# A change to a kernel

A Trainium2 kernel in raw Bass. Each change is traced through the code before it is run; then its result is given, and at the end why.

## The inputs

From the reference program:

~~~python
kernel_name = 'mk_adaln_d2_jaxref_r4_17a8da'
~~~

The reference program's inputs, by name, type and shape:

~~~text
L0_attn_x: float32 [4, 1024, 256]
L0_attn_Wq: float32 [256, 256]
L0_attn_bq: float32 [256]
L0_attn_Wk: float32 [256, 256]
L0_attn_bk: float32 [256]
L0_attn_Wv: float32 [256, 256]
L0_attn_bv: float32 [256]
L0_attn_Wo: float32 [256, 256]
L0_attn_bo: float32 [256]
L0_ffn_gamma_light: float32 [256]
L0_ffn_wq_light: float32 [256, 512]
L0_ffn_wkv_light: float32 [256, 1024]
L0_ffn_wo_light: float32 [512, 256]
L0_ffn_q_routing_token: float32 [256]
L0_ffn_kv_routing_token: float32 [256]
L0_ffn_gamma_heavy: float32 [256]
L0_ffn_wq_heavy: float32 [256, 512]
L0_ffn_wkv_heavy: float32 [1024, 256]
L0_ffn_wo_heavy: float32 [512, 256]
L0_c: float32 [4, 256]
L0_wmod: float32 [256, 1536]
L1_attn_time_decay: float32 [256]
L1_attn_time_mix_k: float32 [256]
L1_attn_time_mix_v: float32 [256]
L1_attn_time_mix_r: float32 [256]
L1_attn_Wk: float32 [256, 256]
L1_attn_Wv: float32 [256, 256]
L1_attn_Wr: float32 [256, 256]
L1_attn_Wo: float32 [256, 256]
L1_ffn_wqkv: float32 [2, 256, 1536]
L1_ffn_q_scale: float32 [2, 64]
L1_ffn_k_scale: float32 [2, 64]
L1_ffn_wo: float32 [2, 512, 256]
L1_ffn_ln_g: float32 [2, 256]
L1_ffn_ln_b: float32 [2, 256]
L1_ffn_w1: float32 [2, 256, 1364]
L1_ffn_b1: float32 [2, 1364]
L1_ffn_w2: float32 [2, 682, 256]
L1_ffn_b2: float32 [2, 256]
L1_c: float32 [4, 256]
L1_wmod: float32 [256, 1536]
~~~

## The kernel

This version passes the check below. Parts that the changes do not touch are left out, as marked.

~~~python
from contextlib import ExitStack
import numpy as np
import concourse.bass as bass
from concourse import mybir
F32 = mybir.dt.float32
BF16 = mybir.dt.bfloat16
I32 = mybir.dt.int32
ACT = mybir.ActivationFunctionType
ALU = mybir.AluOpType
AX_X = mybir.AxisListType.X
P = 128
B, T, D = 4, 1024, 256
DK = D // P
TP = T + 1
NB = 512
# ... lines 16 to 20 left out
HEADS, DH = 8, 64
HID = HEADS * DH
HM = HID // P
NQ, NKV, FETCH = 256, 512, 9.0 / 8.0
# ... lines 25 to 34 left out
ONE = 1
def upto(i, per, k):
    return i * per + k
# ... lines 38 to 46 left out
class Scope:
    def __init__(self, nc, ctx, tag):
        self.nc, self.ctx, self.tag, self.sems = nc, ctx, tag, []
    def sb(self, name, shape, dt=F32):
        return self.ctx.enter_context(self.nc.sbuf_tensor(f"{self.tag}_{name}", shape, dt))
    def ps(self, name, shape=(P, 512), dt=F32):
        return self.ctx.enter_context(self.nc.psum_tensor(f"{self.tag}_{name}", list(shape), dt))
# ... lines 54 to 64 left out
def modulation_stage(nc, g, d):
    with ExitStack() as ctx:
# ... lines 67 to 73 left out
        s_load, s_exp, s_c, s_mm, s_v, s_zero = (s.sem(x) for x in ("load", "exp", "c", "mm", "v", "zero"))
        MOD = g["MOD"]
        with nc.Block() as block:
            @block.sync
            def _(sp):
                for l in range(2):
                    sp.dma_start(c[:, l], d["cT"][l].rearrange("(k p) b -> p k b", p=P)).then_inc(s_load, 16)
                    sp.dma_start(w[:, l], d["wmod"][l].rearrange("(k p) n -> p k n", p=P)).then_inc(s_load, 16)
                sp.dma_start(g["X"][:, :, :], d["xT"].rearrange("(k p) n -> p k n", p=P)).then_inc(s_load, 16)
                for name in ("ones", "ident", "blk64", "rot64"):
                    sp.dma_start(g[name][:, :], d[name]).then_inc(s_load, 16)
                sp.wait_ge(s_load, ONE + 16 * 9)
            @block.gpsimd
            def _(pool):
                pool.memset(g["bias"][:, 0:1], LN_EPS).then_inc(s_zero, 1)
                for n, v in enumerate((1.0, 8.0, 16.0)):
                    pool.memset(g["bias"][:, n + 1:n + 2], float(np.log(v)) + 0.5 * LN_SHIFT * LN2).then_inc(s_zero, 1)
                pool.wait_ge(s_zero, ONE + 4)
            @block.scalar
            def _(act):
                act.wait_ge(s_load, ONE + 16 * 9)
                act.activation(e[:, :, :, :], c[:, :, :, :], ACT.Exp, scale=-1.0).then_inc(s_exp, 1)
            @block.tensor
            def _(pe):
                pe.wait_ge(s_c, ONE + 3)
                for l in range(2):
                    for m in range(12):
                        for k in range(DK):
                            ins = pe.matmul(pm[:, l, m, :], w[:, l, k, m * P:(m + 1) * P], c[:, l, k, :],
                                            start=(k == 0), stop=(k == DK - 1))
                ins.then_inc(s_mm, 1)
            @block.vector
            def _(dve):
# ... lines 107 to 117 left out
                sc = v[:, :, 1:5:3, :]
# ... lines 119 to 128 left out
def norm_stage(nc, g, d, tag, layer, which, route=False):
    with ExitStack() as ctx:
        s = Scope(nc, ctx, tag)
        xc, sq, h, hs = (s.sb(n, [P, DK, NB]) for n in ("xc", "sq", "h", "hs"))
        lv, rs, l2, r2 = (s.sb(n, [P, NB]) for n in ("lv", "rs", "l2", "r2"))
        p_mean, p_var, p_nn = s.ps("p_mean"), s.ps("p_var"), s.ps("p_nn")
        s_mean, s_xc, s_sq, s_var, s_rs, s_v, s_a, s_h = (
            s.sem(x) for x in ("mean", "xc", "sq", "var", "rs", "v", "a", "h"))
        s_h2, s_nn, s_n2, s_r2, s_rt, s_st, s_out, s_load, s_y = (
            s.sem(x) for x in ("h2", "nn", "n2", "r2_", "rt", "st", "out", "load", "y"))
        MOD, X, Y = g["MOD"], g["X"], g["Y"]
# ... lines 140 to 149 left out
            def _(sp):
                if route:
                    sp.dma_start(rtok[:, :, :], d["rtok"].rearrange("(k p) r -> p k r", p=P)).then_inc(s_load, 16)
                    for b, c in blocks(sp):
                        i = b * NBLK + c
                        sp.wait_ge(s_st, ONE + i + 1)
                        sp.dma_start(g["s_dram"][bass.ds(2 * b, 2), bass.ds(c * NB, NB)], srow[:, :]).then_inc(s_out, 16)
                    sp.wait_ge(s_out, ONE + 16 * B * NBLK)
# ... lines 158 to 235 left out
def split_stage(nc, g, d):
    with ExitStack() as ctx:
# ... lines 238 to 242 left out
        lv, rs = s.sb("lv", [P, NB]), s.sb("rs", [P, NB])
# ... lines 244 to 252 left out
        X, MOD = g["X"], g["MOD"]
# ... lines 254 to 325 left out
            def _(pool):
                pool.memset(v[:, :, :, A_HD:A_HD + 1], 1.0).then_inc(s_ini, 1)
                pool.memset(v[:, :, :, A_HD + 1:32], 0.0).then_inc(s_ini, 1)
                for b, c, i in blocks(pool):
                    pool.wait_ge(s_c2, ONE + i + 1)
                    pool.wait_ge(s_c3, ONE + i)
                    pool.tensor_tensor(r2[:, :, :], r1[:, :, :], part[:, 1, :, :], ALU.subtract).then_inc(s_r2, 1)
# ... lines 333 to 370 left out
def causal_stage(nc, g, d):
# ... lines 372 to 374 left out
    NT = T // P
    steps = [(n, kt) for n in range(2) for kt in range(4 * n + 4)]
    units = [(t, c, j) for t in range(NT) for c in range(t // 4 + 1) for j in range(4)]
    NS, NU = 4 * len(steps), len(units)
    PER_STEP = -(-NU // (len(steps) - 4))
    SPLIT, TURN = len(steps) - 4, len(steps) - 2
    with ExitStack() as ctx:
# ... lines 382 to 385 left out
        mp, nm, m_r = s.sb("mp", [P, NT, 2, 4]), s.sb("nm", [P, NT, 4]), s.sb("m_r", [P, NT, 4])
        n3 = s.sb("n3", [P, NT, 4, 32], BF16)
        mt = s.sb("mt", [P, T], BF16)
        pt = s.sb("pt", [P, 2, 4, 512])
# ... lines 390 to 394 left out
        p_o, p_m = s.ps("p_o"), s.ps("p_m")
# ... lines 396 to 399 left out
        s_mx = (s_mxa, s_mxb)
# ... lines 401 to 407 left out
        with nc.Block() as block:
            @block.sync
            def _(sp):
                for dst, name in ((mqk, "mqk"), (mkq, "mkq"), (idb, "idb"), (den, "den")):
                    sp.dma_start(dst[:, :], d[name]).then_inc(s_load, 16)
                def load(r, u):
# ... lines 414 to 456 left out
            def _(pe):
# ... lines 458 to 487 left out
                def values(r, u, st, j):
                    n, kt = steps[st]
                    c0 = max(0, kt * P - n * 512)
                    if j == 0 and kt == 0:
                        pe.wait_ge(s_oe, ONE + upto(r, 2, n))
                    pe.wait_ge(s_ex, ONE + upto(r, NS, 4 * st + j + 1))
                    pe.matmul(p_o[32 * j:32 * j + 32, c0:512], vg[u][:, kt, j, :], pt[:, st % 2, j, c0:512],
                              start=(kt == 0), stop=(kt == 4 * n + 3), tile_position=(0, 32 * j)).then_inc(s_pv, 1)
# ... lines 496 to 528 left out
            def _(act):
                act.preload_act_table_set("exp_and_others")
                def body(r, i, u, more):
                    for st, (n, kt) in enumerate(steps):
                        c0 = max(0, kt * P - n * 512)
                        for j in range(4):
                            act.wait_ge(s_st, ONE + upto(r, NS, 4 * st + j + 1))
                            act.wait_ge(s_pv, ONE + upto(r, NS, max(0, 4 * st - 7 + j)))
                            act.activation(pt[:, st % 2, j, c0:512], p_s[j][:, c0:512], ACT.Exp).then_inc(s_ex, 1)
                rounds(act, body)
            @block.vector
            def _(dve):
                dve.wait_ge(s_ini, ONE + 2 + RING)
                def maximum(r, n):
                    t, c, j = units[n]
                    c0, c1 = 512 * c, min((t + 1) * P, 512 * (c + 1))
                    dve.wait_ge(s_s1, ONE + upto(r, NU, n + 1))
                    dve.tensor_reduce(mp[:, t, c, j:j + 1], p_1[n % 2][:, 0:c1 - c0], AX_X, ALU.max).then_inc(s_mx[n % 2], 1)
                def split_maxima(r):
                    link = Chain(dve, s_dv, r, 6)
                    for half in s_mx:
                        dve.wait_ge(half, ONE + upto(r, NU // 2, NU // 2))
# ... lines 551 to 562 left out
                def copy_sums(r, n):
                    dve.wait_ge(s_pv, ONE + upto(r, NS, 16 if n == 0 else NS))
                    dve.wait_ge(s_on, ONE + 2 * r)
                    dve.tensor_copy(osb[:, n, :], p_o[:, :]).then_inc(s_oe, 1)
# ... lines 567 to 592 left out
    with ExitStack() as ctx:
# ... lines 594 to 598 left out
        s_load, s_mm, s_t, s_x = (s.sem(x) for x in ("load", "mm", "t_", "x"))
        X, MOD = g["X"], g["MOD"]
# ... lines 601 to 604 left out
        with nc.Block() as block:
            @block.sync
            def _(sp):
                sp.dma_start(wo[:, :, :], d["wo16"].rearrange("(k p) n -> p k n", p=P)).then_inc(s_load, 16)
                sp.dma_start(bo[:, :], d["bo"]).then_inc(s_load, 16)
            @block.tensor
            def _(pe):
                pe.wait_ge(s_load, ONE + 32)
                for b, c, i in blocks(pe):
                    for n in range(DK):
                        pe.wait_ge(s_t, ONE + upto(i, DK, n))
                        for k in range(A_G):
                            ins = pe.matmul(p_w[n][:, :], wo[:, k, n * P:(n + 1) * P], OA[:, bass.ds(b * A_G + k, 1), bass.ds(c * NB, NB)],
                                            start=(k == 0), stop=(k == A_G - 1))
                        ins.then_inc(s_mm, 1)
            @block.scalar
            def _(act):
                act.wait_ge(s_load, ONE + 32)
                for b, c, i in blocks(act):
                    for n in range(DK):
                        act.wait_ge(s_mm, ONE + upto(i, DK, n + 1))
                        act.wait_ge(s_x, ONE + upto(i, DK, n))
                        act.activation(t_[:, n, :], p_w[n][:, :], ACT.Identity, bias=bo[:, n:n + 1]).then_inc(s_t, 1)
            @block.vector
            def _(dve):
                for b, c, i in blocks(dve):
                    for n in range(DK):
                        dve.wait_ge(s_t, ONE + upto(i, DK, n + 1))
                        x = X[:, n, bass.ds(b * T + c * NB, NB)]
                        dve.scalar_tensor_tensor(x, t_[:, n, :], MOD[:, 0, bass.ds(b, 1), 4 + n], x, ALU.mult,
                                                 ALU.add).then_inc(s_x, 1)
def routing_stage(nc, g, d):
    with ExitStack() as ctx:
        s = Scope(nc, ctx, "ro")
        CH = T // 16
        S, t, e, sc, gt, eq, cs, sel, f, one = (s.sb(n, [P, CH]) for n in "S t e sc gt eq cs sel f one".split())
# ... lines 641 to 643 left out
        mx, u, nm, sm, L, Tt, C, cnt, tk, need = (s.sb(n, [P, 1]) for n in "mx u nm sm L Tt C cnt tk need".split())
        row, row8, rowr = s.sb("row", [1, P]), s.sb("row8", [1, 8]), s.sb("rowr", [1, P])
        slots, fs = s.sb("slots", [8, T]), s.sb("fs", [8, T])
        p_row, p_one, p_t = s.ps("p_row"), s.ps("p_one"), s.ps("p_t")
# ... lines 648 to 651 left out
        with nc.Block() as block:
            @block.sync
            def _(sp):
                sp.dma_start(S[:, :], g["s_dram"].rearrange("r (a c) -> (r a) c", c=CH)).then_inc(s_load, 16)
                for dst, name in ((blk, "blk16"), (low, "low16"), (rc, "rc"), (bits, "bits")):
                    sp.dma_start(dst[:, :], d[name]).then_inc(s_load, 16)
                sp.wait_ge(s_fin, ONE + 1)
                sp.dma_start(g["slot_dram"].rearrange("r (a c) -> (r a) c", c=CH), cs[:, :]).then_inc(s_st, 16)
                sp.dma_start(g["f_dram"].rearrange("r (a c) -> (r a) c", c=CH), f[:, :]).then_inc(s_st, 16)
                sp.wait_ge(s_st, ONE + 32)
                sp.dma_start(slots[:, :], g["slot_dram"]).then_inc(s_ld, 16)
                sp.dma_start(fs[:, :], g["f_dram"]).then_inc(s_ld, 16)
            @block.gpsimd
            def _(pool):
                pool.memset(one[:, :], 1.0).then_inc(s_ini, 1)
                pool.memset(Tt[:, :], 0.0).then_inc(s_ini, 1)
                pool.wait_ge(s_ini, ONE + 2)
            @block.tensor
            def _(pe):
                pe.wait_ge(s_load, ONE + 80)
                pe.wait_ge(s_v, ONE + 1)
                pe.matmul(p_row[0:1, 0:P], mx[:, :], g["ident"][:, :], start=True, stop=True).then_inc(s_pe, 1)
                pe.wait_ge(s_v, ONE + 3)
                pe.wait_ge(s_ini, ONE + 2)
                pe.matmul(p_one[:, 0:1], rowr[:, :], one[0:1, 0:1], start=True, stop=True).then_inc(s_pe, 1)
# ... lines 677 to 695 left out
                ins.then_inc(s_tr, 1)
            @block.scalar
            def _(act):
                act.preload_act_table_set(LN_EXP)
                with act.Fori(0, N_ITERS - 1) as i:
                    act.wait_ge(s_iv, ONE + 3 * i + 2)
                    act.activation(e[:, :], t[:, :], ACT.Exp, bias=nm[:, :], accum_out=sm[:, :]).then_inc(s_ia, 1)
                    act.wait_ge(s_ip, ONE + i + 1)
                    act.activation(L[:, :], p_one[:, 0:1], ACT.Ln).then_inc(s_ia, 1)
                act.wait_ge(s_v, ONE + 6)
                act.activation(sc[:, :], t[:, :], ACT.Exp).then_inc(s_a, 1)
            @block.vector
            def _(dve):
                link = Chain(dve, s_v, 0, 6)
                dve.wait_ge(s_load, ONE + 80)
                dve.wait_ge(s_ini, ONE + 2)
                link(dve.tensor_reduce(mx[:, :], S[:, :], AX_X, ALU.max))
                dve.wait_ge(s_pe, ONE + 1)
# ... lines 714 to 716 left out
                dve.wait_ge(s_pe, ONE + 2)
                link(dve.tensor_copy(mx[:, :], p_one[:, 0:1]))
                link(dve.tensor_copy(u[:, :], rc[:, 0:1]))
                with dve.Fori(0, N_ITERS - 1) as i:
                    dve.tensor_scalar(t[:, :], S[:, :], u[:, :], None, ALU.min).then_inc(s_iv, 1)
                    dve.tensor_scalar(nm[:, :], mx[:, :], u[:, :], -1.0, ALU.min, ALU.mult).then_inc(s_iv, 1)
                    dve.wait_ge(s_iv, ONE + 3 * i + 2)
                    dve.wait_ge(s_ia, ONE + 2 * i + 2)
                    dve.tensor_scalar(u[:, :], L[:, :], nm[:, :], rc[:, 1:2], ALU.subtract, ALU.subtract).then_inc(s_iv, 1)
# ... lines 726 to 757 left out
                dve.tensor_tensor(f[:, :], f[:, :], sc[:, :], ALU.add).then_inc(s_fin, 1)
                dve.wait_ge(s_tr, ONE + 1)
                dve.tensor_copy(g["SLOT"][:, :], p_t[:, 0:64]).then_inc(s_low, 1)
                dve.tensor_copy(g["FAC"][:, :], p_t[:, 64:128]).then_inc(s_low, 1)
def window_stage(nc, g, d, tag, local, layer=0):
    with ExitStack() as ctx:
        s = Scope(nc, ctx, tag)
        KW = 2 * WIN if local else WIN
        RN = 2 if local else 1
        MH = HM // RN
# ... lines 768 to 774 left out
        pr = s.sb("pr", [P, 2, 2, MH, KW])
        pt = s.sb("pt", [P, 2, 512])
        os_ = s.sb("os", [P, HM, WIN])
        nm, sm = s.sb("nm", [P, 2, 2, MH]), s.sb("sm", [P, 2, 2, MH])
        p_q, p_v, p_t, p_o = s.ps("p_q"), s.ps("p_v"), s.ps("p_t"), s.ps("p_o")
        p_s = [s.ps(f"p_s{e}") for e in range(2)]
        names = "load ini gx pq pk pv qe ke ve sc mx ex rs pr tr tea teb o oe wo out ss ro sq x1 n rn a rt ad".split()
        (s_load, s_ini, s_gx, s_pq, s_pk, s_pv, s_qe, s_ke, s_ve, s_sc, s_mx, s_ex, s_rs, s_pr, s_tr, s_tea, s_teb,
         s_o, s_oe, s_wo, s_out, s_ss, s_ro, s_sq, s_x1, s_n, s_rn, s_a, s_rt, s_ad) = (s.sem(x) for x in names)
        s_te = (s_tea, s_teb)
        X, Y, Z, MOD = g["X"], g["Y"], g.get("Z"), g["MOD"]
# ... lines 786 to 811 left out
        with nc.Block() as block:
            @block.sync
            def _(sp):
                src = d["local"][layer] if local else d["light"]
                for dst, name in ((wq, "wq"), (wk, "wk"), (wv, "wv"), (wo, "wo")):
                    sp.dma_start(dst[:, :, :], src[name].rearrange("(k p) n -> p k n", p=P)).then_inc(s_load, 16)
                sp.dma_start(gam[:, :], src["gam"]).then_inc(s_load, 16)
                if local:
                    sp.dma_start(mask[:, :, :], d["mask"]).then_inc(s_load, 16)
                    sp.dma_start(idb[:, :], d["idb"]).then_inc(s_load, 16)
                    sp.dma_start(tab[:, :, :], d["tab"]).then_inc(s_load, 16)
            @block.gpsimd
            def _(pool):
                pool.wait_ge(s_load, ONE + 16 * NLOAD)
                for buf in (kt, qt):
                    pool.memset(buf[:, :, :, :], 0.0).then_inc(s_ini, 1)
                pool.memset(v[:, :, :], 0.0).then_inc(s_ini, 1)
                pool.wait_ge(s_ini, ONE + 3)
# ... lines 830 to 852 left out
            def _(pe):
                pe.wait_ge(s_load, ONE + 16 * NLOAD)
                pe.wait_ge(s_ini, ONE + 3)
# ... lines 856 to 884 left out
                def scores(w, i, r):
# ... lines 886 to 888 left out
                    for e in range(2):
                        pe.wait_ge(s_ex, ONE + upto(i, NE, ((r - 1) * 2 + e + 1) * MH if r else 0))
# ... lines 891 to 899 left out
                        ins.then_inc(s_sc, 1)
                def transposes(i, j):
                    r, e = j // 2, j % 2
                    pe.wait_ge(s_pr, ONE + upto(i, NJ, j + 1))
                    if local:
                        pe.wait_ge(s_te[1 - e], ONE + upto(i, RN, (j + 1) // 2))
                    else:
                        pe.wait_ge(s_te[e], ONE + i)
                    flat = pr[:, r, e, :, :].rearrange("p m n -> p (m n)")
                    for x in range(4):
                        ins = pe.transpose(p_tt[e][:, x * P:(x + 1) * P], flat[:, x * P:(x + 1) * P], g["ident"][:, :])
                    ins.then_inc(s_tr, 1)
                def values(w, i, j):
                    r, e = j // 2, j % 2
                    pe.wait_ge(s_te[e], ONE + upto(i, RN, r + 1))
# ... lines 915 to 925 left out
                    ins.then_inc(s_o, 1)
# ... lines 927 to 934 left out
                def body(w, i, nxt):
                    n = i + 1
                    project_q(n)
                    if local:
# ... lines 939 to 942 left out
                        values(w, i, 0)
# ... lines 944 to 946 left out
                        values(w, i, 1)
                        transposes(i, 2)
                        turn(n, 1)
                        values(w, i, 2)
                        transposes(i, 3)
                        project_v(n)
                        values(w, i, 3)
                    else:
# ... lines 955 to 958 left out
                        for j in range(2):
                            values(w, i, j)
# ... lines 961 to 974 left out
            def _(act):
                act.preload_act_table_set(EXP)
                act.wait_ge(s_load, ONE + 16 * NLOAD)
                act.wait_ge(s_ini, ONE + 3)
# ... lines 979 to 982 left out
                def scaled(i, x):
                    act.wait_ge(s_ad, ONE + 2 * i)
                    act.wait_ge(s_ro, ONE + 2 * i)
                    act.activation(xe[:, x, :], (p_q, p_k)[x][:, :], ACT.Copy, scale=gam[:, x:x + 1]).then_inc(s_x1, 1)
                def roots(i):
                    act.wait_ge(s_n, ONE + 2 * i + 2)
                    act.activation(n2[:, :, :], n2[:, :, :], ACT.Ln, scale=float(2 ** LN_SHIFT)).then_inc(s_rn, 1)
                    act.wait_ge(s_rn, ONE + upto(i, 2, 1))
                    act.activation(n2[:, :, :], n2[:, :, :], ACT.Exp, scale=-0.5, bias=g["bias"][:, 1:2]).then_inc(s_rn, 1)
                def queries(i):
                    act.wait_ge(s_pq, ONE + i + 1)
                    act.wait_ge(s_sc, ONE + NJ * i)
                    for e in range(2):
                        rows = slice(64 * e, 64 * e + 64)
                        ins = act.activation(qt[rows, e, :, :].rearrange("p m n -> p (m n)"), p_q[rows, :], ACT.Copy,
                                             scale=float(DH) ** -0.5)
                    ins.then_inc(s_qe, 1)
                def value_copy(w, i):
                    act.wait_ge(s_pv, ONE + i + 1)
                    act.wait_ge(s_o, ONE + NJ * i)
                    act.activation(v[:, w[2], :], p_v[:, :], ACT.Copy).then_inc(s_ve, 1)
                def exps(i, r, e):
                    j = 2 * r + e
                    act.wait_ge(s_mx, ONE + upto(i, NJ, j + 1))
                    act.wait_ge(s_tr, ONE + NJ * i)
                    for mi in range(MH):
                        act.activation(pr[:, r, e, mi, :], p_s[e][:, mi * KW:(mi + 1) * KW], ACT.Exp,
                                       bias=nm[:, r, e, mi:mi + 1], accum_out=sm[:, r, e, mi:mi + 1]).then_inc(s_ex, 1)
                def turned(i, j):
                    act.wait_ge(s_tr, ONE + upto(i, NJ, j + 1))
                    act.wait_ge(s_o, ONE + upto(i, NJ, max(0, j - 1)))
                    act.activation(pt[:, 1, :], p_tt[1][:, :], ACT.Copy).then_inc(s_te[1], 1)
                def body(w, i, nxt):
# ... lines 1016 to 1018 left out
                    if local:
# ... lines 1020 to 1024 left out
                        turned(i, 1)
                        scaled(n, 1)
                        roots(n)
                        turned(i, 3)
                    else:
                        queries(n)
                        turned(i, 1)
                    act.wait_ge(s_o, ONE + upto(i, NJ, NJ))
                    act.wait_ge(s_wo, ONE + i)
                    act.activation(os_[:, :, :].rearrange("p m n -> p (m n)"), p_o[:, :], ACT.Copy).then_inc(s_oe, 1)
# ... lines 1035 to 1045 left out
            def _(dve):
                dve.wait_ge(s_load, ONE + 16 * NLOAD)
                dve.wait_ge(s_ini, ONE + 3)
# ... lines 1049 to 1052 left out
                def rotated(w, i, x):
                    dve.wait_ge(s_ro, ONE + upto(i, 2, x + 1))
                    dve.wait_ge(s_qe if x == 0 else s_ke, ONE + i)
                    t_ = tab[:, 2 * x + 1:2 * x + 2, bass.ds(off(w), WIN)].to_broadcast([P, HM, WIN])
                    dve.tensor_tensor(halves(tb[:, x]), halves(p_ro[:, :]), t_, ALU.mult).then_inc(s_rt, 1)
                def finish(w, i, x):
                    dve.wait_ge(s_ad, ONE + upto(i, 2, x + 1))
                    dve.wait_ge(s_rn, ONE + 2 * i + 2)
                    dve.wait_ge(s_sc, ONE + NJ * i)
                    if x == 0:
                        for e in range(2):
                            rows = slice(64 * e, 64 * e + 64)
                            ins = dve.scalar_tensor_tensor(qt[rows, e, :, :], halves(tb[rows, 0]), 8.0, halves(n2[rows, 0]),
# ... lines 1066 to 1069 left out
                def keys(i):
                    dve.wait_ge(s_pk, ONE + i + 1)
                    dve.wait_ge(s_sc, ONE + NJ * i)
                    dve.tensor_copy(kt[:, :, 0, :], halves(p_k[:, :])).then_inc(s_ke, 1)
                def maxima(i, r):
                    for e in range(2):
                        dve.wait_ge(s_sc, ONE + upto(i, NJ, 2 * r + e + 1))
                        dve.tensor_reduce(nm[:, r, e, :], p_s[e][:, :].rearrange("p (m n) -> p m n", m=MH), AX_X,
                                          ALU.max, negate=True).then_inc(s_mx, 1)
                def normalise(i, r):
                    for e in range(2):
                        j = 2 * r + e
                        dve.wait_ge(s_ex, ONE + upto(i, NE, (j + 1) * MH))
                        dve.reciprocal(sm[:, r, e, :], sm[:, r, e, :]).then_inc(s_rs, 1)
                        dve.wait_ge(s_rs, ONE + upto(i, NJ, j + 1))
                        dve.tensor_tensor(pr[:, r, e, :, :], pr[:, r, e, :, :],
                                          sm[:, r, e, :].rearrange("p (m o) -> p m o", o=1).to_broadcast([P, MH, KW]),
                                          ALU.mult).then_inc(s_pr, 1)
                def turned(i, j):
                    dve.wait_ge(s_tr, ONE + upto(i, NJ, j + 1))
                    dve.wait_ge(s_o, ONE + upto(i, NJ, max(0, j - 1)))
                    dve.tensor_copy(pt[:, 0, :], p_tt[0][:, :]).then_inc(s_te[0], 1)
# ... lines 1092 to 1103 left out
                def body(w, i, nxt):
                    n = i + 1
                    normalise(i, 0)
                    if local:
                        maxima(i, 1)
                        turned(i, 0)
                        norms(n, 0)
                        normalise(i, 1)
                        rotated(nxt, n, 0)
                        norms(n, 1)
                        turned(i, 2)
# ... lines 1115 to 1117 left out
                    else:
                        keys(n)
                        turned(i, 0)
                    maxima(n, 0)
                    add(w, i)
                if local:
                    for x in range(2):
                        norms(0, x)
                        rotated((0, 0, 0), 0, x)
                    for x in range(2):
                        finish((0, 0, 0), 0, x)
                else:
                    keys(0)
                maxima(0, 0)
                windows(dve, body)
def routed_stage(nc, g, d):
    with ExitStack() as ctx:
        s = Scope(nc, ctx, "rt")
        NTL = T // P
        wq, wk, wv = (s.sb(n, [P, DK, HID]) for n in ("wq", "wk", "wv"))
        wo = s.sb("wo", [P, HM, D])
        gam = s.sb("gam", [P, DK])
        hb = s.sb("hb", [P, DK, T])
        xt = s.sb("xt", [P, NTL, D])
# ... lines 1142 to 1148 stand in the diff
        os_ = s.sb("os", [P, 2, HM, P])
        rt = s.sb("rt", [P, 2, D])
        sb_, fb = s.sb("sb", [P, T]), s.sb("fb", [P, T])
# ... lines 1152 to 1160 stand in the diff
        with nc.Block() as block:
            @block.sync
            def _(sp):
                src = d["heavy"]
                for dst, name in ((wq, "wq"), (wk, "wk"), (wv, "wv"), (wo, "wo")):
                    sp.dma_start(dst[:, :, :], src[name].rearrange("(k p) n -> p k n", p=P)).then_inc(s_load, 16)
                for dst, a in ((gam, src["gam"]), (iota, d["iota"]), (iop, d["iop"])):
                    sp.dma_start(dst[:, :], a).then_inc(s_load, 16)
                with sp.Fori(0, B) as b:
                    sp.wait_ge(s_out, ONE + 4 * b)
# ... lines 1171 to 1176 stand in the diff
                with pe.Fori(0, B) as b:
                    pe.wait_ge(s_in, ONE + 48 * b + 48)
                    pe.wait_ge(s_x, ONE + 4 * b)
                    for n in range(4):
                        if n >= 2:
                            pe.wait_ge(s_te, ONE + upto(b, 4, n - 1))
                        for q in range(2):
                            for k in range(DK):
                                t = 2 * n + q
                                ins = pe.transpose(pa[n % 2][:, q * D + k * P:q * D + (k + 1) * P], hb[:, k, t * P:(t + 1) * P],
                                                   g["ident"][:, :])
                        ins.then_inc(s_tr, 1)
                    pe.wait_ge(s_te, ONE + upto(b, 4, 4))
                    pe.wait_ge(s_oh, ONE + 2 * NTL * b + 2 * NTL)
                    for k in range(DK):
                        for t in range(NTL):
                            ins = pe.matmul(pa[k][:, :], xt[:, t, k * P:(k + 1) * P], gk[:, t, :], start=(t == 0), stop=(t == NTL - 1))
                        ins.then_inc(s_ga, 1)
                    for k in range(DK):
                        for t in range(NTL):
                            ins = pe.matmul(ps[0][:, k * NQ:(k + 1) * NQ], xt[:, t, k * P:(k + 1) * P], gq[:, t, :],
                                            start=(t == 0), stop=(t == NTL - 1))
                    ins.then_inc(s_ga, 1)
                    for m in range(NKV // P):
                        for t in range(NTL):
                            ins = pe.matmul(p_f[:, m:m + 1], gk[:, t, m * P:(m + 1) * P], FAC[:, bass.ds(t * 8 + 2 * b + 1, 1)],
                                            start=(t == 0), stop=(t == NTL - 1))
                    ins.then_inc(s_f, 1)
                    pe.wait_ge(s_ge, ONE + upto(b, 3, 3))
                    pe.wait_ge(s_fe, ONE + b + 1)
                    n = 0
                    for m in range(HM):
                        if n >= 2:
                            pe.wait_ge(s_pe, ONE + upto(b, 10, n - 1))
                        for k in range(DK):
                            ins = pe.matmul(pa[n % 2][:, :], wk[:, k, m * P:(m + 1) * P], ck[:, k, :], start=(k == 0), stop=(k == DK - 1))
                        ins.then_inc(s_pj, 1)
                        n += 1
                    for m in range(NKV // P):
                        pe.wait_ge(s_pe, ONE + upto(b, 10, n - 1))
                        for k in range(DK):
                            ins = pe.matmul(pa[n % 2][:, :], ck[:, k, m * P:(m + 1) * P], wv[:, k, :], start=(k == 0), stop=(k == DK - 1))
                        ins.then_inc(s_pj, 1)
                        n += 1
                    for m2 in range(2):
                        pe.wait_ge(s_pe, ONE + upto(b, 10, n - 1))
                        for m in (2 * m2, 2 * m2 + 1):
                            for k in range(DK):
                                ins = pe.matmul(pa[n % 2][:, (m % 2) * NQ:(m % 2 + 1) * NQ], wq[:, k, m * P:(m + 1) * P], cq[:, k, :],
                                                start=(k == 0), stop=(k == DK - 1))
                        ins.then_inc(s_pj, 1)
                        n += 1
                    pe.wait_ge(s_pe, ONE + upto(b, 10, 10))
# ... lines 1230 to 1251 stand in the diff
                        for x in range(4):
# ... lines 1253 to 1258 stand in the diff
                            ins = pe.matmul(pa[q][:, 0:D], os_[:, q, k, :], wo[:, k, :], start=(k == 0), stop=(k == HM - 1))
                        ins.then_inc(s_r, 1)
                    pe.wait_ge(s_re, ONE + upto(b, 2, 2))
                    pe.wait_ge(s_st, ONE + upto(b, 2, 2))
                    n = 0
                    for k in range(DK):
                        for hf in range(2):
                            if n >= 2:
                                pe.wait_ge(s_x, ONE + upto(b, 4, n - 1))
                            for q in range(2):
                                ins = pe.matmul(pa[n % 2][:, :], rt[:, q, k * P:(k + 1) * P], st[:, q, hf * 512:(hf + 1) * 512],
                                                start=(q == 0), stop=(q == 1))
                            ins.then_inc(s_out, 1)
                            n += 1
# ... lines 1273 to 1278 stand in the diff
                        act.activation(xt[:, 2 * n:2 * n + 2, :].rearrange("p t n -> p (t n)"), pa[n % 2][:, :], ACT.Copy).then_inc(s_te, 1)
                    for k in range(DK):
                        act.wait_ge(s_ga, ONE + upto(b, 3, k + 1))
                        act.activation(ck[:, k, :], pa[k][:, :], ACT.Copy, scale=gam[:, k:k + 1]).then_inc(s_ge, 1)
                    act.wait_ge(s_ga, ONE + upto(b, 3, 3))
                    for k in range(DK):
                        ins = act.activation(cq[:, k, :], ps[0][:, k * NQ:(k + 1) * NQ], ACT.Copy, scale=gam[:, k:k + 1])
                    ins.then_inc(s_ge, 1)
                    for n in range(HM):
                        act.wait_ge(s_pj, ONE + upto(b, 10, n + 1))
                        act.activation(kT[:, n, :], pa[n % 2][:, :], ACT.Copy).then_inc(s_pe, 1)
                    act.wait_ge(s_fe, ONE + b + 1)
                    for n in range(NKV // P):
                        act.wait_ge(s_pj, ONE + upto(b, 10, n + 5))
# ... lines 1293 to 1305 stand in the diff
                            act.wait_ge(s_o, ONE + upto(b, NU, j + 1))
                            act.activation(os_[:, q, :, :].rearrange("p m n -> p (m n)"), p_o[:, :], ACT.Copy).then_inc(s_oe, 1)
                    for q in range(2):
                        act.wait_ge(s_r, ONE + upto(b, 2, q + 1))
                        act.activation(rt[:, q, :], pa[q][:, 0:D], ACT.Copy).then_inc(s_re, 1)
            @block.vector
            def _(dve):
                dve.wait_ge(s_load, ONE + 16 * 7)
                with dve.Fori(0, B) as b:
                    for t in range(NTL):
                        dve.tensor_scalar(gk[:, t, :], iota[:, :], SLOT[:, bass.ds(t * 8 + 2 * b + 1, 1)], None,
                                          ALU.is_equal).then_inc(s_oh, 1)
                        dve.tensor_scalar(gq[:, t, :], iota[:, 0:NQ], SLOT[:, bass.ds(t * 8 + 2 * b, 1)], None,
                                          ALU.is_equal).then_inc(s_oh, 1)
                    dve.wait_ge(s_in, ONE + 48 * b + 48)
                    for q in range(2):
                        dve.scalar_tensor_tensor(st[:, q, :], sb_[:, :], iop[:, q:q + 1], fb[:, :], ALU.is_equal,
# ... lines 1323 to 1339 stand in the diff
                            dve.wait_ge(s_out, ONE + upto(b, 4, n + 1))
                            x = X[:, k, bass.ds(b * T + hf * 512, 512)]
                            dve.scalar_tensor_tensor(x, pa[n % 2][:, :], MOD[:, 0, bass.ds(b, 1), 10 + k], x, ALU.mult,
                                                     ALU.add).then_inc(s_x, 1)
                            n += 1
def mixing_stage(nc, g, d):
    with ExitStack() as ctx:
        s = Scope(nc, ctx, "mx")
        wv, wr, wo = (s.sb(n, [P, DK, D]) for n in ("wv", "wr", "wo"))
        pv = s.sb("pv", [P, 3, DK])
        dd, om = s.sb("dd", [P, DK]), s.sb("om", [P, 2, DK])
        st = s.sb("st", [P, DK, TP])
        tv = s.sb("tv", [P, 2, DK, T])
        inp = s.sb("inp", [P, 2, DK, T])
        vv, rr, oo = (s.sb(n, [P, DK, 512]) for n in ("vv", "rr", "oo"))
        p_v, p_r, p_w = ([s.ps(f"{n}{k}") for k in range(DK)] for n in ("p_v", "p_r", "p_w"))
        names = "load ini d om scan t in v r ve re w oo x".split()
        s_load, s_ini, s_d, s_om, s_scan, s_t, s_in, s_v, s_r, s_ve, s_re, s_w, s_oo, s_x = (s.sem(x) for x in names)
        X, Y, MOD = g["X"], g["Y"], g["MOD"]
        with nc.Block() as block:
            @block.sync
            def _(sp):
                for dst, name in ((wv, "WvT"), (wr, "WrT"), (wo, "WoT")):
                    sp.dma_start(dst[:, :, :], d["mix"][name].rearrange("(k p) n -> p k n", p=P)).then_inc(s_load, 16)
                sp.dma_start(pv[:, :, :], d["mix"]["vec"]).then_inc(s_load, 16)
            @block.gpsimd
            def _(pool):
                pool.wait_ge(s_load, ONE + 64)
                pool.memset(st[:, :, 0:1], 0.0).then_inc(s_ini, 1)
                pool.tensor_scalar(om[:, :, :], pv[:, 1:3, :], -1.0, 1.0, ALU.mult, ALU.add).then_inc(s_om, 1)
                pool.wait_ge(s_om, ONE + 1)
                pool.wait_ge(s_ini, ONE + 1)
                with pool.Fori(0, B) as b:
                    for k in range(DK):
                        pool.wait_ge(s_scan, ONE + upto(b, DK, k + 1))
                        pool.wait_ge(s_in, ONE + 4 * b)
                        for n in range(2):
                            pool.tensor_tensor(tv[:, n, k, :], st[:, k, 0:T], om[:, n, k:k + 1].to_broadcast([P, T]), ALU.mult).then_inc(s_t, 1)
            @block.tensor
            def _(pe):
                pe.wait_ge(s_load, ONE + 64)
                with pe.Fori(0, B) as b:
                    pe.wait_ge(s_in, ONE + 4 * b + 4)
                    for c in range(2):
                        cs = slice(c * 512, (c + 1) * 512)
# ... lines 1385 to 1401 left out
            def _(act):
                act.wait_ge(s_load, ONE + 64)
                act.activation(dd[:, :], pv[:, 0, :], ACT.Exp).then_inc(s_d, 1)
                act.wait_ge(s_d, ONE + 1)
                act.activation(dd[:, :], dd[:, :], ACT.Exp, scale=-1.0).then_inc(s_d, 1)
                with act.Fori(0, B) as b:
                    for c in range(2):
                        for m in range(DK):
                            act.wait_ge(s_v, ONE + upto(b, 4, 2 * c + m + 1))
                            act.wait_ge(s_w, ONE + upto(b, 4, 2 * c))
                            act.activation(vv[:, m, :], p_v[m][:, :], ACT.Copy).then_inc(s_ve, 1)
# ... lines 1413 to 1417 left out
            def _(dve):
                dve.wait_ge(s_load, ONE + 64)
                dve.wait_ge(s_d, ONE + 2)
                dve.wait_ge(s_ini, ONE + 1)
                with dve.Fori(0, B) as b:
                    for k in range(DK):
                        dve.wait_ge(s_t, ONE + 4 * b)
                        dve.tensor_tensor_scan(st[:, k, 1:TP], dd[:, k:k + 1].to_broadcast([P, T]), Y[:, k, col(b, 0, T)],
                                               0.0, ALU.mult, ALU.add).then_inc(s_scan, 1)
                    dve.wait_ge(s_r, ONE + 4 * b)
                    for k in range(DK):
                        for n in range(2):
                            dve.wait_ge(s_t, ONE + upto(b, 4, 2 * k + n + 1))
                            dve.scalar_tensor_tensor(inp[:, n, k, :], Y[:, k, col(b, 0, T)], pv[:, n + 1, k:k + 1],
                                                     tv[:, n, k, :], ALU.mult, ALU.add).then_inc(s_in, 1)
# ... lines 1433 to 1442 left out
def mlp_stage(nc, g, d, tag, layer):
    with ExitStack() as ctx:
# ... lines 1445 to 1449 left out
        lv, rs = s.sb("lv", [P, NB]), s.sb("rs", [P, NB])
        ge = s.sb("ge", [P, 2, NB])
        hh = s.sb("hh", [P, FM, NB])
        p_mean, p_var = s.ps("p_mean"), s.ps("p_var")
        p_a, p_g = ([s.ps(f"{n}{k}") for k in range(2)] for n in ("p_a", "p_g"))
        p_w = [s.ps(f"p_w{k}") for k in range(DK)]
        names = "load mean xc sq var rs a v hn a_ ge hh w y".split()
        s_load, s_mean, s_xc, s_sq, s_var, s_rs, s_l, s_v, s_hn, s_a, s_ge, s_hh, s_w, s_y = (s.sem("s" + x) for x in names)
# ... lines 1458 to 1463 left out
        with nc.Block() as block:
            @block.sync
            def _(sp):
                src = d["mlp"][layer]
                sp.dma_start(w1[:, :, :, :], src["w1"].rearrange("(k p) a n -> p k a n", p=P)).then_inc(s_load, 16)
                sp.dma_start(w2[:, :, :], src["w2"].rearrange("(k p) n -> p k n", p=P)).then_inc(s_load, 16)
                sp.dma_start(vec[:, :], src["vec"]).then_inc(s_load, 16)
            @block.tensor
            def _(pe):
# ... lines 1473 to 1484 left out
                def body(w, i, nxt):
                    pe.wait_ge(s_hn, ONE + i + 1)
                    for m in range(FM):
# ... lines 1488 to 1491 left out
                        for x, pp in enumerate((p_a, p_g)):
                            pe.wait_ge((s_hh, s_ge)[x], ONE + upto(i, FM, max(0, m - 1)))
# ... lines 1494 to 1509 left out
            def _(act):
# ... lines 1511 to 1514 left out
                def root(i):
                    act.wait_ge(s_var, ONE + i + 1)
                    act.wait_ge(s_v, ONE + 2 * i)
                    act.activation(lv[:, :], p_var[:, :], ACT.Ln, bias=g["bias"][:, 0:1]).then_inc(s_l, 1)
                    act.wait_ge(s_l, ONE + i + 1)
                    act.activation(rs[:, :], lv[:, :], ACT.Exp, scale=-0.5).then_inc(s_rs, 1)
                def body(w, i, nxt):
                    for m in range(FM):
# ... lines 1523 to 1526 left out
                        act.activation(ge[:, m % 2, :], p_g[m % 2][:, :], ACT.Gelu, bias=vec[:, FM + m:FM + m + 1]).then_inc(s_ge, 1)
# ... lines 1528 to 1533 left out
            def _(dve):
# ... lines 1535 to 1539 left out
                def norm(i):
                    link = Chain(dve, s_v, i, 2)
                    dve.wait_ge(s_rs, ONE + i + 1)
# ... lines 1543 to 1549 left out
                def body(w, i, nxt):
                    for m in range(FM):
# ... lines 1552 to 1554 left out
                        dve.wait_ge(s_ge, ONE + upto(i, FM, m + 1))
# ... lines 1556 to 1566 left out
def output_stage(nc, g, d, out, last=True):
    with ExitStack() as ctx:
        s = Scope(nc, ctx, "out")
        s_x, s_out = s.sem("x"), s.sem("o")
        X, Y, MOD = g["X"], g["Y"], g["MOD"]
        with nc.Block() as block:
            @block.vector
            def _(dve):
                with dve.Fori(0, B) as b:
                    for k in range(DK):
                        x = X[:, k, bass.ds(b * T, T)]
                        if last:
                            ins = dve.scalar_tensor_tensor(x, Y[:, k, col(b, 0, T)], MOD[:, 1, bass.ds(b, 1), 10 + k], x, ALU.mult, ALU.add)
                        else:
                            ins = dve.tensor_copy(x, x)
                        ins.then_inc(s_x, 1)
            @block.sync
            def _(sp):
                with sp.Fori(0, B) as b:
                    for k in range(DK):
                        sp.wait_ge(s_x, ONE + upto(b, DK, k + 1))
                        sp.dma_start(out[k * P:(k + 1) * P, bass.ds(b * T, T)], X[:, k, bass.ds(b * T, T)]).then_inc(s_out, 16)
                sp.wait_ge(s_out, ONE + 16 * B * DK)
# ... lines 1590 to 1635 left out
            def _(pool):
                for b in range(B):
                    pool.memset(g[name][:, :, b * TP:b * TP + 1], 0.0).then_inc(s_zero, 1)
                pool.memset(g[name][:, :, B * TP:], 0.0).then_inc(s_zero, 1)
                pool.wait_ge(s_zero, ONE + B + 1)
def constants():
# ... lines 1642 to 1677 left out
    sc = (base[None, :] ** power[:, None]).astype(np.float32)
    sc = np.concatenate([sc, sc], -1)
# ... lines 1680 to 1751 left out
~~~

## The check

Each version is built for the chip and then run in the instruction-level simulator with its race detector on. The run must end, and the outputs must be finite and agree with the reference within bounds. A version can fail by a data race, a semaphore race, a deadlock, NaN or inf, wrong values, a read of memory that it has not written, or a refusal by the build. The simulator fills memory that was never written with NaN and refuses most reads of bytes that still belong to an earlier tile. The race detector takes semaphore waits and drains, with what follows from them, as order. Queue order serves between TensorE's matmuls and transposes, except in the row-tile case below; on another engine it does not order a compute instruction's write after an earlier compute instruction's read, whatever the distance. It also counts as data races, when nothing orders them, two engines on one PSUM bank and 32-partition quadrant, reads included; two matmuls from different row tiles of one tiling mode into one bank and quadrant; and two Pool instructions in which different Q7 cores both read or both write the same 16 partitions, the cores being counted from each operand's start partition. A wait on an engine's compute instruction covers its earlier compute instructions. Most reads of SBUF or PSUM bytes last written under another tensor's name are refused, padding included.

## Change 1, to the kernel above

~~~diff
--- before.py
+++ after.py
@@ -1142,7 +1142,8 @@
         gk, gq = s.sb("gk", [P, NTL, NKV]), s.sb("gq", [P, NTL, NQ])
         ck, cq = s.sb("ck", [P, DK, NKV]), s.sb("cq", [P, DK, NQ])
         fs = s.sb("fs", [P, NKV // P])
-        kT, qT = s.sb("kT", [P, HM, NKV]), s.sb("qT", [P, HM, NQ])
+        kT = s.sb("kT", [P, HM, NKV])
+        qT = s.sb("qT", [P, 2, HM, NQ])
         v = s.sb("v", [P, NKV // P, HID])
         pr, pt = s.sb("pr", [P, 2, NKV]), s.sb("pt", [P, 2, NKV])
         nm, sm = s.sb("nm", [P, 2]), s.sb("sm", [P, 2])
@@ -1152,9 +1153,9 @@
         st = s.sb("st", [P, 2, T])
         iota, iop = s.sb("iota", [P, NKV]), s.sb("iop", [P, 2])
         pa = [s.ps(f"pa{i}") for i in range(2)]
-        ps, p_t, p_o, p_f = [s.ps(f"ps{i}") for i in range(2)], s.ps("p_t"), s.ps("p_o"), s.ps("p_f")
-        names = "load in tr te oh ga ge f fe pj pe sc mx ex rs pr tp tc o oe r re st x out".split()
-        (s_load, s_in, s_tr, s_te, s_oh, s_ga, s_ge, s_f, s_fe, s_pj, s_pe, s_sc, s_mx, s_ex, s_rs, s_pr,
+        ps, p_o, p_f = [s.ps(f"ps{i}") for i in range(3)], s.ps("p_o"), s.ps("p_f")
+        names = "load ini in tr te oh ga ge f fe pj pe sc mx ex rs pr tp tc o oe r re st x out".split()
+        (s_load, s_ini, s_in, s_tr, s_te, s_oh, s_ga, s_ge, s_f, s_fe, s_pj, s_pe, s_sc, s_mx, s_ex, s_rs, s_pr,
          s_tp, s_tc, s_o, s_oe, s_r, s_re, s_st, s_x, s_out) = (s.sem(x) for x in names)
         X, Y, MOD, SLOT, FAC = g["X"], g["Y"], g["MOD"], g["SLOT"], g["FAC"]
         NU = 2 * HEADS
@@ -1171,6 +1172,9 @@
                     sp.dma_start(hb[:, :, :], Y[:, :, col(b, 0, T)]).then_inc(s_in, 16)
                     sp.dma_start(sb_[:, :], g["slot_dram"][bass.ds(2 * b, 1), :].to_broadcast([P, T])).then_inc(s_in, 16)
                     sp.dma_start(fb[:, :], g["f_dram"][bass.ds(2 * b, 1), :].to_broadcast([P, T])).then_inc(s_in, 16)
+            @block.gpsimd
+            def _(pool):
+                pool.memset(qT[:, :, :, :], 0.0).then_inc(s_ini, 1)
             @block.tensor
             def _(pe):
                 pe.wait_ge(s_load, ONE + 16 * 7)
@@ -1230,22 +1234,19 @@
                     def score(j):
                         qt_, h = divmod(j, HEADS)
                         m, e = divmod(h, 2)
-                        rows = slice(64 * e, 64 * e + 64)
-                        if j >= 2:
-                            pe.wait_ge(s_ex, ONE + upto(b, NU, j - 1))
-                        pe.matmul(ps[j % 2][:, :], qT[rows, m, qt_ * P:(qt_ + 1) * P], kT[rows, m, :], start=True, stop=True)\
+                        if j >= 3:
+                            pe.wait_ge(s_ex, ONE + upto(b, NU, j - 2))
+                        pe.matmul(ps[j % 3][:, :], qT[:, e, m, qt_ * P:(qt_ + 1) * P], kT[:, m, :], start=True, stop=True)\
                           .then_inc(s_sc, 1)
-                    score(0)
-                    for j in range(NU):
+                    def transposes(j):
+                        pe.wait_ge(s_pr, ONE + upto(b, NU, j + 1))
+                        pe.wait_ge(s_tc, ONE + upto(b, NU, max(0, j - 1)))
+                        for x in range(4):
+                            ins = pe.transpose(pa[j % 2][:, x * P:(x + 1) * P], pr[:, j % 2, x * P:(x + 1) * P], g["ident"][:, :])
+                        ins.then_inc(s_tp, 1)
+                    def values(j):
                         qt_, h = divmod(j, HEADS)
                         m, e = divmod(h, 2)
-                        if j + 1 < NU:
-                            score(j + 1)
-                        pe.wait_ge(s_pr, ONE + upto(b, NU, j + 1))
-                        pe.wait_ge(s_tc, ONE + upto(b, NU, j))
-                        for x in range(4):
-                            ins = pe.transpose(p_t[:, x * P:(x + 1) * P], pr[:, j % 2, x * P:(x + 1) * P], g["ident"][:, :])
-                        ins.then_inc(s_tp, 1)
                         pe.wait_ge(s_tc, ONE + upto(b, NU, j + 1))
                         if h == 0:
                             pe.wait_ge(s_oe, ONE + upto(b, 2, qt_))
@@ -1253,6 +1254,15 @@
                             ins = pe.matmul(p_o[64 * e:64 * e + 64, m * P:(m + 1) * P], v[:, x, h * DH:(h + 1) * DH],
                                             pt[:, j % 2, x * P:(x + 1) * P], start=(x == 0), stop=(x == 3), tile_position=(0, 64 * e))
                         ins.then_inc(s_o, 1)
+                    score(0)
+                    score(1)
+                    transposes(0)
+                    for j in range(NU):
+                        if j + 2 < NU:
+                            score(j + 2)
+                        if j + 1 < NU:
+                            transposes(j + 1)
+                        values(j)
                     for q in range(2):
                         pe.wait_ge(s_oe, ONE + upto(b, 2, q + 1))
                         for k in range(HM):
@@ -1273,6 +1283,7 @@
             @block.scalar
             def _(act):
                 act.wait_ge(s_load, ONE + 16 * 7)
+                act.wait_ge(s_ini, ONE + 1)
                 with act.Fori(0, B) as b:
                     for n in range(4):
                         act.wait_ge(s_tr, ONE + upto(b, 4, n + 1))
@@ -1293,13 +1304,16 @@
                         act.activation(v[:, n, :], pa[n % 2][:, :], ACT.Copy, scale=fs[:, n:n + 1]).then_inc(s_pe, 1)
                     for n in range(2):
                         act.wait_ge(s_pj, ONE + upto(b, 10, n + 9))
-                        act.activation(qT[:, 2 * n:2 * n + 2, :].rearrange("p m n -> p (m n)"), pa[n % 2][:, :], ACT.Copy,
-                                       scale=float(DH) ** -0.5).then_inc(s_pe, 1)
+                        for e in range(2):
+                            rows = slice(64 * e, 64 * e + 64)
+                            ins = act.activation(qT[rows, e, 2 * n:2 * n + 2, :].rearrange("p m n -> p (m n)"), pa[n % 2][rows, :],
+                                                 ACT.Copy, scale=float(DH) ** -0.5)
+                        ins.then_inc(s_pe, 1)
                     for j in range(NU):
                         act.wait_ge(s_mx, ONE + upto(b, NU, j + 1))
                         if j >= 2:
                             act.wait_ge(s_tp, ONE + upto(b, NU, j - 1))
-                        act.activation(pr[:, j % 2, :], ps[j % 2][:, :], ACT.Exp, bias=nm[:, j % 2:j % 2 + 1],
+                        act.activation(pr[:, j % 2, :], ps[j % 3][:, :], ACT.Exp, bias=nm[:, j % 2:j % 2 + 1],
                                        accum_out=sm[:, j % 2:j % 2 + 1]).then_inc(s_ex, 1)
                         if j % HEADS == HEADS - 1:
                             q = j // HEADS
@@ -1323,17 +1337,27 @@
                                                  ALU.mult).then_inc(s_st, 1)
                     dve.wait_ge(s_f, ONE + b + 1)
                     dve.tensor_copy(fs[:, :], p_f[:, 0:NKV // P]).then_inc(s_fe, 1)
-                    for j in range(NU):
+                    def maximum(j):
                         dve.wait_ge(s_sc, ONE + upto(b, NU, j + 1))
-                        dve.tensor_reduce(nm[:, j % 2:j % 2 + 1], ps[j % 2][:, :], AX_X, ALU.max, negate=True).then_inc(s_mx, 1)
+                        dve.tensor_reduce(nm[:, j % 2:j % 2 + 1], ps[j % 3][:, :], AX_X, ALU.max, negate=True).then_inc(s_mx, 1)
+                    def normalise(j):
                         dve.wait_ge(s_ex, ONE + upto(b, NU, j + 1))
                         dve.reciprocal(sm[:, j % 2:j % 2 + 1], sm[:, j % 2:j % 2 + 1]).then_inc(s_rs, 1)
                         dve.wait_ge(s_rs, ONE + upto(b, NU, j + 1))
                         dve.tensor_scalar(pr[:, j % 2, :], pr[:, j % 2, :], sm[:, j % 2:j % 2 + 1], None, ALU.mult).then_inc(s_pr, 1)
+                    def turned(j):
                         dve.wait_ge(s_tp, ONE + upto(b, NU, j + 1))
-                        if j >= 2:
-                            dve.wait_ge(s_o, ONE + upto(b, NU, j - 1))
-                        dve.tensor_copy(pt[:, j % 2, :], p_t[:, :]).then_inc(s_tc, 1)
+                        dve.wait_ge(s_o, ONE + upto(b, NU, max(0, j - 1)))
+                        dve.tensor_copy(pt[:, j % 2, :], pa[j % 2][:, :]).then_inc(s_tc, 1)
+                    maximum(0)
+                    maximum(1)
+                    normalise(0)
+                    for j in range(NU):
+                        turned(j)
+                        if j + 2 < NU:
+                            maximum(j + 2)
+                        if j + 1 < NU:
+                            normalise(j + 1)
                     n = 0
                     for k in range(DK):
                         for hf in range(2):
~~~

### Trace

1. Hunks in order.
 - Allocation: `qT` becomes `[P, 2, HM, NQ]` fp32 (4 KiB to 8 KiB per partition).
 - PSUM: `ps` goes from 2 to 3 banks and `p_t` goes; semaphore `s_ini` is added.
 - Pool: one memset of `qT`, incrementing `s_ini`.
 - PE: `score(j)` uses `ps[j % 3]`, the whole 128 rows of `qT[:, e, m, ...]` and `kT[:, m, :]`. `transposes(j)` uses `pa[j % 2]`; `values(j)` becomes a function; the loop is skewed to score j+2, transposes j+1, values j.
 - ACT: waits `s_ini`; writes `qT` in two half-row pieces; Exp reads `ps[j % 3]`.
 - DVE: `maximum`, `normalise`, `turned`, with skewed order.

2. Space. PSUM tiles before: pa 2, ps 2, p_t, p_o, p_f = 7. After: pa 2, ps 3, p_o, p_f = 7, of 8 banks. SBUF grows by 4 KiB. The stage's printed tiles come to about 126 KiB, but the globals are declared in left-out lines, so the total cannot be formed exactly. X at [P, 2, 4096] fp32 and Y of similar size add about 65 KiB, which stays well below the roughly 208 KiB usable.

3. Is every byte of `qT` written before PE reads it? The memset covers all of it, and ACT waits `s_ini >= ONE + 1` before anything else. ACT then writes rows 0..63 of plane 0 and rows 64..127 of plane 1, for n = 0 (m 0, 1) and n = 1 (m 2, 3). PE waits `s_pe` at `upto(b, 10, 10)`, which carries the order from Pool through ACT. The opposite halves stay zero in every round, because no later instruction writes them. Head h = 2m + e lies at rows 64e of chunk m, so the K=128 product equals the earlier K=64 one. The piece `qT[rows, e, 2n:2n+2, :]` flattens to [64, 512], matching `pa[n % 2][rows, :]`. Only the second activation increments, and a wait on it covers the first. This closes.

4. Is `ps[j % 3]` free when reused? `score(j)` for j >= 3 waits `s_ex` at j - 2, meaning Exp j - 3 is complete. Exp j - 3 itself waited `s_mx` at j - 2, so the maximum has finished reading too. For j = 0 the bank `ps[0]` last held the cq gather, which ACT reads before its third `s_ge`; PE waits `s_ge` at 3 before the projections. Across rounds, the transposes of j = 13..15 waited `s_pr`, which follows those Exps. The banks are ordered.

5. Is `pa[j % 2]` free? On entry, PE has waited `s_pe` at 10, so ACT's projection copies are done. `transposes(j)` then waits `s_tc` at max(0, j - 1), so the copy from j - 2 is done. `pt[:, j % 2]` is rewritten by `turned(j)` after `s_o` at j - 1, meaning values j - 2 is complete. Both counts match the two-deep rings.

6. `nm`, `sm` and `pr`. `maximum(j + 2)` writes `nm[:, j % 2]` that Exp j reads. DVE issues it in loop trip j, after `normalise(j)` waited `s_ex` at j + 1, so Exp j is done. Exp j writes `pr[:, j % 2]` and `sm[:, j % 2]` after `s_tp` at j - 1. Transposes j - 2 waited `s_pr` at j - 1, so normalise j - 2 is done as well. No race follows here.

7. Liveness, first trips, b = 0.
 - PE: score 0, score 1, then `transposes(0)` waits `s_pr` 1.
 - DVE: maxima 0 and 1, then normalise 0 after Exp 0. `s_pr` reaches 1.
 - PE trip 0: score 2 without a wait, then `transposes(1)` needs `s_pr` 2. DVE trip 0: turned 0 (`s_tp` 1), maximum 2 (`s_sc` 3), normalise 1 (`s_ex` 2). All are reachable, and `values(0)` gets `s_tc` 1.
 - PE trip 2: score 4 needs `s_ex` 2; transposes 3 needs `s_pr` 4, thus Exp 3, which needs `s_mx` 4 and `s_tp` 2. DVE's turned 2 needs `s_o` 1, given by values 0. These trips advance.

8. The ACT loop has one more wait at the end of a head group. After Exp j, under `if j % HEADS == HEADS - 1:`, it executes `act.wait_ge(s_o, ONE + upto(b, NU, j + 1))` before copying `p_o` to `os_`. The first such point is j = 7, where `s_o` must reach ONE + 8. Can PE produce the eighth `s_o` while ACT stands there?
 - `s_o` is incremented once per `values(j)`, so the eighth comes from `values(7)`.
 - In PE trip j = 7 the order is `score(9)`, `transposes(8)`, `values(7)`.
 - `score(9)` waits `s_ex` at 7: Exps 0..6 are done, so it passes.
 - `transposes(8)` waits `s_pr` at 9. The ninth `s_pr` comes from `normalise(8)`.
 - `normalise(8)`, in DVE trip 7, first waits `s_ex` at 9, which is Exp 8.
 - Exp 8 is ACT's next loop trip, behind the wait on `s_o` at 8.

9. Does anything break the ring? The earlier PE order was score j+1, transposes j, values j, so `values(7)` did not need Exp 8; the skew is what adds that need. Could PE pass `values(7)` ahead of `transposes(8)`? The Trainium skill's PSUM page states that matmuls start and complete in program order, and its tensor page limits the queue's reordering to weight loads; a transpose is a matmul. The wait on `s_pr` stands in PE's stream before `values(7)`. ACT's queue is strict FIFO, so Exp 8 cannot overtake the copy either.
 No other line increments `s_o`, `s_pr` or `s_ex` in this stage's printed loops. The left-out lines lie outside this stage. The cycle is ACT copy 0 → values 7 → transposes 8 → normalise 8 → Exp 8 → ACT copy 0.

10. Is a race met before that? Steps 3 to 6 found orders for all changed accesses of trips 0 to 7. The scores now use the full array, so row tiles disappear. The values write `p_o` through column tiles only, at 64e. `s_ini` has one increment and one constant wait. Nothing precedes the stall.

11. Forecast: the first batch of the routed stage stops at the end of the first eight heads. ACT holds at `s_o >= ONE + 8`, PE at `s_pr >= ONE + 9`, and DVE at `s_ex >= ONE + 9`. This holds on every schedule, because it rests on program order and exact counts. The reshaped `qT`, the banks and the rings are sound by comparison, so a deadlock is the expected first failure.

Verdict before the run: it deadlocks (chance of passing: 2 in 100).

### Result

The version deadlocked.

~~~text
DeadlockException: Deadlock detected!
simulate(): machine quiescent with 8 timeline(s) still parked — deadlock:
  Core 0: PE waits for DVE, DVE waits for ACT, ACT waits for PE.
  The program has branches, so an instruction said to be still to come may never run.
  Core 0: PE is stuck at I-7211 (EventSemaphore, just before kernel.py:1245): rt_pr (Sem116) is 9 and must be >= 10. DVE I-7685 (TensorScalarPtr, kernel.py:1347) adds 1 on each pass of its loop, and DVE is stuck in that loop at I-7773; 15 more instructions would add to it.
  Core 0: DVE is stuck at I-7773 (Reciprocal, kernel.py:1345): rt_ex (Sem114) is 9 and must be >= 10. ACT I-7450 (Activation, kernel.py:1316) adds 1 on each pass of its loop, and ACT is stuck in that loop at I-7486; 15 more instructions would add to it.
  Core 0: ACT is stuck at I-7486 (Activation, kernel.py:1321): rt_o (Sem119) is 8 and must be >= 9. PE I-7115 (Matmult, kernel.py:1254) adds 1 on each pass of its loop, and PE is stuck in that loop at I-7211; 15 more instructions would add to it.
  Core 0: PL is stuck at I-7924 (EventSemaphore, just before kernel.py:61): barrier_Pool_Activation_PE_DVE_SP_gather (Sem96) is 0 and must be >= 4. SP I-7921 (Drain) would add 1, but comes 8 instructions after I-13929, where SP is stuck; 79 more instructions would add to it.
  Core 0: SP is stuck at I-13929 (FusedRegOps, just before kernel.py:1172): rt_out (Sem125) is 1 and must be >= 5. PE I-7345 (Matm
~~~

## Trying a fix

Steps 8 and 9 found this cycle. With `ONE` = 1, `rt_pr` 9 of 10 is PE before `transposes(8)`, `rt_ex` 9 of 10 is DVE in `normalise(8)`, and `rt_o` 8 of 9 is ACT before copy 0. The message is cut in SP's line.

~~~diff
--- before.py
+++ after.py
@@ -1316,7 +1316,7 @@
                         act.activation(pr[:, j % 2, :], ps[j % 3][:, :], ACT.Exp, bias=nm[:, j % 2:j % 2 + 1],
                                        accum_out=sm[:, j % 2:j % 2 + 1]).then_inc(s_ex, 1)
-                        if j % HEADS == HEADS - 1:
-                            q = j // HEADS
-                            act.wait_ge(s_o, ONE + upto(b, NU, j + 1))
+                        if j in (HEADS, NU - 1):
+                            q = 0 if j == HEADS else 1
+                            act.wait_ge(s_o, ONE + upto(b, NU, (q + 1) * HEADS))
                             act.activation(os_[:, q, :, :].rearrange("p m n -> p (m n)"), p_o[:, :], ACT.Copy).then_inc(s_oe, 1)
                     for q in range(2):
~~~

Exp 8 now precedes copy 0, so `transposes(8)` and then `values(7)` can run. The copy waits for eight `s_o`, while `values(8)` still waits for `s_oe`, so `p_o` is not overwritten early. Copy 1 follows Exp 15, whose successors need nothing more from ACT. Counts per batch stay 2 and 16, and no space is added. The risk left is a fault beyond the old stall, such as in the half-row writes or bank reuse. Chance of passing: 90 in 100.

The patched version passed the check.

The run confirms that the patch cures the cycle with the PE and DVE skew kept; the patched version was not run on a chip. Copy 0 now stands behind Exp 8. This puts `values(8)` behind nothing new: it needed Exp 8 already, through `normalise(8)`, `transposes(8)` and `turned(8)`. The other place to mend is PE's order: `values(7)` ahead of `transposes(8)` in trip 7, with ACT's lines left as they were; that version was not run. The passing run covers all hunks together; none was tested alone.

## Why change 1 failed

The deciding rule comes from the code's waits: each engine's stream is in order, so a wait must not need, through any chain of engines, a later instruction of its own stream. Before the change, nothing that PE issued up to `values(7)` needed Exp 8, so the copy's wait was safe where it stood. A chip would hang too: the Trainium skill's page on debugging hangs names an unsatisfiable set of semaphore waits as a cause.

The trace in hindsight. The forecast was right. Steps 8 and 9 decided it, and they hold, as do the thresholds of step 11. Step 2 miscounts the stage's printed tiles: with the larger `qT` they come to about 118 KiB per partition, not 126, and its conclusion that they fit still stands. Its figure for the globals rested on left-out lines and an estimate. The first run settles the cycle; in the patched version the checker accepts the buffer orders of steps 3 to 6.

To carry over. When a loop on one engine is skewed to issue the next trip's work before this trip's, check every wait that another engine places at the end of a group: its count must not need, through any chain, work that the waiting engine does only after that wait, such as its own next trip.
